# A change to a kernel

A Trainium2 kernel in Tile. Each change is traced through the code before it is run; then its result is given, and at the end why.

## The inputs

From the reference program:

~~~python
kernel_name = 'mk_adj_ffn_d1_adj_256_a23c91'
def setup_inputs(seed: int = 0):
    np.random.seed(seed)
    _w = jnp.asarray
    def _rec_inputs():
        import jax
        import jax.numpy as jnp
        _gk = jax.random.key(seed)
        x = -0.000929 + 1 * jax.random.normal(jax.random.fold_in(_gk, 1), (4096, 256), jnp.float32)
        _w = (1.0 + jnp.arange(4096, dtype=jnp.float32)) ** -0.5
        _w = _w / _w.mean()
        _pij = jnp.clip(0.0078125 * _w[:, None] * _w[None, :], 0.0, 1.0)
        _a = jax.random.uniform(jax.random.fold_in(_gk, 2), (4096, 4096)) < _pij
        adj = _a.astype(jnp.int32)
        return x, adj
    x, adj = _rec_inputs()
    def _L0_gnn_setup():
        import jax, jax.numpy as jnp
        import numpy as np
        N, IN_DIM, OUT_DIM, HEADS = (4096, 256, 256, 4)
        HEAD_DIM = OUT_DIM // HEADS
        NEG_INF = -9000000000000000.0
        LN_EPS = 1e-05
        key = jax.random.key(seed)
        ks = jax.random.split(key, 8)
        x = jax.random.normal(ks[0], (N, IN_DIM), dtype=jnp.float32)
        adj = jax.random.randint(ks[1], (N, N), 0, 2, dtype=jnp.int32)
        W = jax.random.normal(ks[2], (HEADS, IN_DIM, HEAD_DIM), dtype=jnp.float32) * (1.0 / np.sqrt(IN_DIM))
        a1 = jax.random.normal(ks[3], (HEADS, HEAD_DIM), dtype=jnp.float32) * (1.0 / np.sqrt(2 * HEAD_DIM))
        a2 = jax.random.normal(ks[4], (HEADS, HEAD_DIM), dtype=jnp.float32) * (1.0 / np.sqrt(2 * HEAD_DIM))
        Wr = jax.random.normal(ks[5], (IN_DIM, OUT_DIM), dtype=jnp.float32) * (1.0 / np.sqrt(IN_DIM))
        br = jax.random.normal(ks[6], (OUT_DIM,), dtype=jnp.float32) * 0.01
        gamma = jnp.ones((OUT_DIM,), dtype=jnp.float32)
        beta = jnp.zeros((OUT_DIM,), dtype=jnp.float32)
        return {'x': x, 'adj': adj, 'W': W, 'a1': a1, 'a2': a2, 'Wr': Wr, 'br': br, 'gamma': gamma, 'beta': beta}
    _L0_gnn_all = _L0_gnn_setup()
    _L0_gnn_in = {k: v for k, v in _L0_gnn_all.items() if k in ('W', 'a1', 'a2', 'Wr', 'br', 'gamma', 'beta', )}
    del _L0_gnn_all
    def _L0_ffn_setup():
        import jax, jax.numpy as jnp
        import numpy as np
        TOP_K = 2
        key = jax.random.key(seed)
        ks = jax.random.split(key, 4)
        B, L, D, H, E = (8, 4096, 256, 1024, 8)
        s = 0.02
        return {'x': jax.random.normal(ks[0], (B, L, D), jnp.float32), 'Wg': jax.random.normal(ks[1], (D, E), jnp.float32) * s, 'bg': jnp.zeros((E,), jnp.float32), 'W1': jax.random.normal(ks[2], (E, D, H), jnp.float32) * s, 'b1': jnp.zeros((E, H), jnp.float32), 'W2': jax.random.normal(ks[3], (E, H, D), jnp.float32) * s, 'b2': jnp.zeros((E, D), jnp.float32)}
    _L0_ffn_all = _L0_ffn_setup()
    _L0_ffn_in = {k: v for k, v in _L0_ffn_all.items() if k in ('Wg', 'bg', 'W1', 'b1', 'W2', 'b2', )}
    del _L0_ffn_all
    return {
        "x": x,
        "adj": adj,
        "L0_gnn_W": _L0_gnn_in["W"],
        "L0_gnn_a1": _L0_gnn_in["a1"],
        "L0_gnn_a2": _L0_gnn_in["a2"],
        "L0_gnn_Wr": _L0_gnn_in["Wr"],
        "L0_gnn_br": _L0_gnn_in["br"],
        "L0_gnn_gamma": _L0_gnn_in["gamma"],
        "L0_gnn_beta": _L0_gnn_in["beta"],
        "L0_ffn_Wg": _L0_ffn_in["Wg"],
        "L0_ffn_bg": _L0_ffn_in["bg"],
        "L0_ffn_W1": _L0_ffn_in["W1"],
        "L0_ffn_b1": _L0_ffn_in["b1"],
        "L0_ffn_W2": _L0_ffn_in["W2"],
        "L0_ffn_b2": _L0_ffn_in["b2"],
    }
~~~

## The kernel

This version passes the check below. Parts that the changes do not touch are left out, as marked.

~~~python
from contextlib import ExitStack
import concourse.bass as bass
import concourse.tile as tile
from concourse import bass_isa, mybir
from concourse._compat import with_exitstack
from concourse.bass import ts
from concourse.masks import make_identity
F32 = mybir.dt.float32
I32 = mybir.dt.int32
BF16 = mybir.dt.bfloat16
AF = mybir.ActivationFunctionType
OP = mybir.AluOpType
AX = mybir.AxisListType
PSUM = bass.MemoryType.PSUM
P = 128
EPS = 1e-5
SLOPE = 0.2
SPREAD = 40.0
BIG = 1e30
TINY = 1e-27
CH = 110
NCH = 3
TT = CH * NCH
LIST = 14 * TT
def over_partitions(vec, n):
    return bass.AP(tensor=vec.tensor, offset=vec.offset, ap=[[0, P], [1, n]])
# ... lines 27 to 46 left out
):
    nc = tc.nc
    N, D = x.shape
    H, _, K = W.shape
    E, _, F = W1.shape
    NT = N // P
    DC = D // P
    FC = F // P
    B = 512
    NB = N // B
    HB = 2
    R = HB * B
    NR = N // R
    EARLY = -(-(2 * (N - R) - E * (TT - 1)) // TT)
    LATE = (2 * N + E * (TT - 1)) // TT - EARLY
    SURE = 17
    KT = -(-N // TT)
    LAG = 6
    W_1, W_2, ID, FIRST, RW = D, D + 1, D + 2, D + 3, D + 4
    TB = B // P
    HK = H * K
    Q = 32
    const = ctx.enter_context(tc.tile_pool(name="const", bufs=1))
    small = ctx.enter_context(tc.tile_pool(name="small", bufs=3))
    ident = const.tile([P, P], F32)
    make_identity(nc, ident)
    lists = nc.dram_tensor("lists", [E * LIST, RW], F32, kind="Internal").ap()
    parts = nc.dram_tensor("parts", [H, N], F32, kind="Internal").ap()
    residual = nc.dram_tensor("residual", [N, D], F32, kind="Internal").ap()
    wg = const.tile([P, DC, Q], F32)
    nc.vector.memset(wg, 0.0)
    nc.scalar.dma_start(wg[:, :, :E], Wg.rearrange("(c p) e -> p c e", p=P))
    bgb = const.tile([P, E], F32)
    nc.scalar.dma_start(bgb, over_partitions(bg, E))
    def numbers(name, shape, pattern, base=0, step=0):
        t = const.tile(shape, F32, name=name)
        nc.gpsimd.iota(
            t, pattern=pattern, base=base, channel_multiplier=step,
            allow_small_or_imprecise_dtypes=True,
        )
        return t
    order = numbers("order", [P, E], [[-1, E]], base=E)
    token = numbers("token", [P, NT], [[P, NT]], step=1)
    filled = numbers("filled", [P, E], [[LIST, E]])
    starts = numbers("starts", [P, E], [[LIST, E]])
    ahead = numbers("ahead", [P, P], [[1, P]], step=-1)
    before = const.tile([P, P], BF16)
    nc.vector.tensor_scalar(before, ahead, 0.0, None, op0=OP.is_gt)
    all1 = const.tile([P, P], BF16)
    nc.vector.memset(all1, 1.0)
    steps = numbers("steps", [P, KT], [[TT, KT]])
    num = numbers("num", [P, LATE], [[1, LATE]])
    inside = numbers("inside", [CH, NCH], [[CH, NCH]], step=1)
    across = numbers("across", [P, CH], [[1, CH]])
    token16 = const.tile([P, 2], BF16)
    nc.vector.tensor_copy(token16, token[:, :2])
    others = const.tile([CH, E], F32)
    def rows_of(mat, b):
        return mat[ts(b, B), :].rearrange("(t p) d -> p t d", p=P)
    def rstd_of(var, n, part=1.0):
        v = small.tile([P, n], F32, tag="v", name="v")
        nc.vector.tensor_scalar(v, var, part, EPS, op0=OP.mult, op1=OP.add)
        s = small.tile([P, n], F32, tag="s", name="s")
        nc.scalar.activation(s, v, AF.Sqrt)
        r = small.tile([P, n], F32, tag="r", name="r")
        nc.vector.reciprocal(r, s)
        q = small.tile([P, n], F32, tag="q", name="q")
# ... lines 114 to 118 left out
    def mean_rstd(src):
        mv = small.tile([P, TB, 2], F32, tag="mv", name="mv")
        for t in range(TB):
            st = small.tile([P, 6], F32, tag="st", name="st")
            nc.vector.bn_stats(st, src[:, t, :])
            nc.vector.bn_aggr(mv[:, t, :], st)
        return mv, rstd_of(mv[:, :, 1], TB)
    def sums_of(name):
        return small.tile([P, TB], F32, tag=name, name=name)
    def spread(src, total, junk):
        off = sums_of("off")
        nc.vector.tensor_scalar(off, total, -1.0 / D, None, op0=OP.mult)
        square = sums_of("square")
        for t in range(TB):
            nc.scalar.activation(
                junk[:, t, :], src[:, t, :], AF.Square, bias=off[:, t : t + 1],
                accum_out=square[:, t : t + 1],
            )
        return off, square
    moe = ctx.enter_context(tc.tile_pool(name="moe", bufs=1))
    fin = ctx.enter_context(tc.tile_pool(name="fin", bufs=1))
    ps = ctx.enter_context(tc.tile_pool(name="ps", bufs=1, space=PSUM))
    gam = fin.tile([P, D], F32)
    bet = fin.tile([P, D], F32)
    hbar = fin.tile([P, H // 2], F32)
    home = [fin]
    def large(name):
        return home[0].tile([P, TB, D], F32, tag="large", name=name, bufs=3)
    def first_large(name):
        return fin.tile([P, TB, D], F32, tag="first", name=name, bufs=2)
    def loaded(name):
        return fin.tile([P, TB, D], F32, tag="loaded", name=name, bufs=2)
    def residuals(name):
        return fin.tile([P, TB, D], F32, tag="residual", name=name, bufs=1)
    def bank(shape, name):
        return ps.tile(shape, F32, tag="bank", name=name, bufs=3)
    tiny = fin.tile([P, 1], F32)
    nc.vector.memset(tiny, TINY)
    xr0 = moe.tile([CH, NCH, RW], F32)
    w10 = moe.tile([P, DC, F], F32)
    b1r = moe.tile([E * FC, P], F32)
    nc.gpsimd.dma_start(b1r, b1.rearrange("e (c p) -> (e c) p", p=P))
    b2r = moe.tile([E * DC, P], F32)
    nc.gpsimd.dma_start(b2r, b2.rearrange("e (c p) -> (e c) p", p=P))
    bT = moe.tile([P, FC + DC, E], F32)
    def turn_biases():
        pb = bank([P, E * FC + E * DC], "pb")
        nc.tensor.transpose(pb[:, : E * FC], b1r, ident[: E * FC, : E * FC])
        nc.tensor.transpose(pb[:, E * FC :], b2r, ident[: E * DC, : E * DC])
        nc.vector.tensor_copy(
            bT[:, :FC], pb[:, : E * FC].rearrange("p (e f) -> p f e", e=E)
        )
        nc.vector.tensor_copy(
            bT[:, FC:], pb[:, E * FC :].rearrange("p (e f) -> p f e", e=E)
        )
    plans = [moe]
    def moe_tile(name, shape, dtype=F32):
        return plans[0].tile(shape, dtype, name=name, bufs=1)
    def tables(tag, width):
        return {
            "expert": moe_tile(f"expert{tag}", [P, width]),
            "mark": moe_tile(f"mark{tag}", [P, width]),
            "own": moe_tile(f"own{tag}", [P, width, E]),
            "place": moe_tile(f"place{tag}", [P, width]),
            "rows": moe_tile(f"rows{tag}", [P, width]),
            "float": moe_tile(f"float{tag}", [P, 2, width]),
            "int": moe_tile(f"int{tag}", [P, 2, width], I32),
            "past": moe_tile(f"past{tag}", [P, width, E]),
            "upto": moe_tile(f"upto{tag}", [P, E]),
        }
    def whole(name, n, least):
        more = moe_tile(f"more{name}", [P, E, KT])
        less = moe_tile(f"less{name}", [P, E])
        nc.vector.tensor_scalar(less, n, least, None, op0=OP.subtract)
        nc.vector.tensor_tensor(
            more, less.unsqueeze(2).to_broadcast([P, E, KT]),
            steps.unsqueeze(1).to_broadcast([P, E, KT]), OP.is_gt,
        )
        tiles = moe_tile(f"tiles{name}", [P, E])
        nc.vector.tensor_reduce(tiles, more, AX.X, OP.add)
        return tiles
    def plan(t, width, n, tiles, used):
        wide = [P, width, E]
        upto, past, own, place = t["upto"], t["past"], t["own"], t["place"]
        nc.vector.tensor_copy(upto, tiles)
        for e in range(1, E):
            nc.vector.tensor_tensor(
                upto[:, e : e + 1], upto[:, e : e + 1], upto[:, e - 1 : e], OP.add
            )
        nc.vector.tensor_tensor(
            past, upto.unsqueeze(1).to_broadcast(wide),
            num[:, :width].unsqueeze(2).to_broadcast(wide), OP.is_le,
        )
        nc.vector.tensor_reduce(t["expert"], past, AX.X, OP.add)
        nc.vector.tensor_tensor(past, past, tiles.unsqueeze(1).to_broadcast(wide), OP.mult)
        nc.vector.tensor_reduce(place, past, AX.X, OP.add)
        nc.vector.tensor_tensor(place, num[:, :width], place, OP.subtract)
        nc.vector.tensor_scalar(
            t["mark"], t["expert"], -1.0, float(E), op0=OP.mult, op1=OP.add
        )
        nc.vector.tensor_tensor(
            own, t["mark"].unsqueeze(2).to_broadcast(wide),
            order.unsqueeze(1).to_broadcast(wide), OP.is_equal,
        )
        if used is not None:
            nc.vector.tensor_tensor(
                past, own, used.unsqueeze(1).to_broadcast(wide), OP.mult
            )
            nc.vector.tensor_reduce(t["rows"], past, AX.X, OP.add)
            nc.vector.tensor_tensor(place, place, t["rows"], OP.add)
        nc.vector.tensor_scalar(place, place, float(TT), None, op0=OP.mult)
        nc.vector.tensor_tensor(past, own, n.unsqueeze(1).to_broadcast(wide), OP.mult)
        nc.vector.tensor_reduce(t["rows"], past, AX.X, OP.add)
        nc.vector.tensor_tensor(t["rows"], t["rows"], place, OP.subtract)
        table = t["float"]
        nc.vector.tensor_scalar(table[:, 0], t["expert"], float(E - 1), None, op0=OP.min)
        nc.vector.scalar_tensor_tensor(
            table[:, 1], t["expert"], float(LIST), place, op0=OP.mult, op1=OP.add
        )
        nc.vector.tensor_scalar(
            table[:, 1], table[:, 1], filled[:, E - 1 :], None, op0=OP.min
        )
        nc.vector.tensor_copy(t["int"], table)
        return t
    early, rest = tables("e", EARLY), {}
    used = moe_tile("used", [P, E])
    count = moe_tile("count", [P, 1], I32)
    def plan_early():
        n = moe_tile("ne", [P, E])
        nc.vector.tensor_tensor(n, filled, starts, OP.subtract)
        tiles = whole("e", n, TT - 0.5)
        plan(early, EARLY, n, tiles, None)
        nc.vector.tensor_tensor(used, early["upto"], tiles, OP.subtract)
        nc.vector.tensor_scalar(used, used, -1.0, float(EARLY), op0=OP.mult, op1=OP.add)
        nc.vector.tensor_scalar(used, used, 0.0, None, op0=OP.max)
        nc.vector.tensor_tensor(used, used, tiles, OP.min)
    def plan_rest():
        plans[0] = work
        rest.update(tables("r", LATE))
        n = moe_tile("nr", [P, E])
        nc.vector.tensor_tensor(n, filled, starts, OP.subtract)
        left = moe_tile("left", [P, E])
        nc.vector.scalar_tensor_tensor(
            left, used, -float(TT), n, op0=OP.mult, op1=OP.add
        )
        tiles = whole("r", left, 0.0)
        plan(rest, LATE, n, tiles, used)
        nc.vector.tensor_copy(count, rest["upto"][:, E - 1 :])
        wide = [CH, LATE, E]
        spare = moe_tile("spare", [CH, LATE, NCH])
        nc.vector.tensor_copy(spare, inside[:, 0:1].unsqueeze(2).to_broadcast(spare.shape))
        theirs = moe_tile("theirs", [CH, LATE])
        nc.vector.tensor_tensor(
            rest["past"][:CH], rest["own"][:CH], others.unsqueeze(1).to_broadcast(wide), OP.mult
        )
        nc.vector.tensor_reduce(theirs, rest["past"][:CH], AX.X, OP.add)
        nc.vector.tensor_scalar(theirs, theirs, inside[:, 0:1], None, op0=OP.subtract)
        new = moe_tile("new", [CH, LATE])
        nc.vector.tensor_scalar(new, rest["place"][:CH], 0.0, None, op0=OP.is_equal)
        nc.vector.scalar_tensor_tensor(
            new, rest["expert"][:CH], float(E), new, op0=OP.is_lt, op1=OP.mult
        )
        nc.vector.tensor_tensor(theirs, theirs, new, OP.mult)
        nc.vector.tensor_tensor(spare[:, :, 0], spare[:, :, 0], theirs, OP.add)
        zeros = moe_tile("zeros", [CH, NCH * RW])
        nc.gpsimd.memset(zeros, 0.0)
        ends = moe_tile("ends", [1, E], I32)
        nc.vector.tensor_copy(ends, filled[0:1, :])
        for e in range(E):
            end = nc.values_load(
                ends[0:1, e : e + 1], engines=[mybir.EngineType.Pool],
                min_val=e * LIST, max_val=e * LIST + N,
                skip_runtime_bounds_check_because="a list holds each token at most once",
            )
            nc.gpsimd.dma_start(
                lists[bass.ds(end, TT), :].rearrange("(p c) d -> p (c d)", p=CH), zeros
            )
        rest["spare"] = spare
    why = "the table holds nothing else"
    def entry(t, row, i, top):
        return nc.values_load(
            t["int"][0:1, row, i : i + 1], engines=[mybir.EngineType.SP],
            min_val=0, max_val=top, skip_runtime_bounds_check_because=why,
        )
    def load_rows_of(t, i, xr):
        first = entry(t, 1, i, E * LIST - TT)
        nc.sync.dma_start(
            xr, lists[bass.ds(first, TT), :].rearrange("(c p) d -> p c d", p=CH)
        )
    def load_first(t, i, w1):
        e = entry(t, 0, i, E - 1)
        nc.sync.dma_start(w1, W1[bass.ds(e, 1)].rearrange("o (c p) f -> p (o c) f", p=P))
    with ExitStack() as layer:
        gat = layer.enter_context(tc.tile_pool(name="gat", bufs=1))
        wall = gat.tile([P, DC, HK + 2 * H], F32)
        wr = gat.tile([P, DC, D], F32)
        brm = gat.tile([P, D], F32)
        ab = large("ab").rearrange("p t d -> p (t d)")[:, : 2 * HK]
        ab = ab.rearrange("p (s k) -> p s k", s=2)
        for c in range(DC):
# ... lines 319 to 328 left out
        for c in range(DC):
            pr = large("wa").rearrange("p t d -> p (t d)")[:, : 2 * HK]
            pr = pr.rearrange("p (s k) -> p s k", s=2)
            nc.vector.tensor_tensor(
                pr, wall[:, c : c + 1, :HK].to_broadcast([P, 2, HK]), ab, OP.mult
            )
            nc.vector.tensor_reduce(
                wall[:, c, HK:], pr.rearrange("p s (h k) -> p (s h) k", h=H), AX.X, OP.add
            )
        nc.vector.tensor_scalar(brm, brm, -1.0, None, op0=OP.add)
        sq = gat.tile([P, H], F32)
        nc.vector.tensor_tensor(sq, wall[:, 0, HK : HK + H], wall[:, 0, HK : HK + H], OP.mult)
        for c in range(1, DC):
            s2 = gat.tile([P, H], F32, name=f"s2{c}")
# ... lines 343 to 346 left out
        long = gat.tile([P, H], F32)
        nc.gpsimd.partition_all_reduce(long, sq, P, bass_isa.ReduceOp.add)
        limit = gat.tile([P, H], F32)
        nc.scalar.activation(limit, long, AF.Sqrt, scale=1.01 * D)
        wide = gat.tile([P, 1], F32)
        nc.vector.tensor_reduce(wide, limit, AX.X, OP.max)
        flag = gat.tile([P, 1], I32)
        nc.vector.tensor_scalar(flag, wide, 0.5 * SPREAD, None, op0=OP.is_gt)
        ha = gat.tile([P, NT, HK], F32)
        unit = gat.tile([P, NT, H, HB + 1], F32)
        nc.gpsimd.memset(unit, 0.0)
        sums = gat.tile([P, DC, NB], F32)
        eb = gat.tile([P, NT, H], F32)
        acc = [
            [
                ps.tile([P, B], F32, tag=f"acc{half}{i}", name=f"acc{half}{i}")
# ... lines 363 to 366 left out
        den = ps.tile([P, B], F32, tag="den")
        nc.vector.memset(den, 0.0)
        turned = {}
        def norm_block(b):
            xb = loaded("xb")
            nc.sync.dma_start(xb, rows_of(x, b))
            mv, r = mean_rstd(xb)
            pt = [bank([P, B], f"pt{c}") for c in range(DC)]
            for t in range(TB):
                xn = fin.tile([P, D], F32, tag="xn", name="xn", bufs=2)
                nc.vector.tensor_scalar(
                    xn, xb[:, t, :], mv[:, t, 0:1], r[:, t : t + 1],
                    op0=OP.subtract, op1=OP.mult,
                )
                for c in range(DC):
                    nc.tensor.transpose(pt[c][:, ts(t, P)], xn[:, ts(c, P)], ident)
            xT = (first_large if b < 2 else large)("xT")
            xT = xT.rearrange("p t d -> p (t d)").rearrange("p (c i) -> p c i", c=DC)
            for c in range(DC):
                nc.scalar.activation(
                    xT[:, c, :], pt[c], AF.Copy, accum_out=sums[:, c, b : b + 1]
                )
            turned[b] = xT
        def project_block(b, apart):
            xT = turned[b]
            sc = small.tile([P, TB, 2 * H], F32, tag="sc", name="sc")
# ... lines 393 to 434 left out
            part = small.tile([P, H, TB], F32, tag="part", name="part")
# ... lines 436 to 445 left out
            sp = small.tile([H * TB, P], F32, tag="sp", name="sp")
# ... lines 447 to 451 left out
        def load_rows(er, b, n):
            src = parts[:, b * B : (b + n) * B]
            nc.scalar.dma_start(
                er,
                bass.AP(
                    tensor=src.tensor, offset=src.offset, ap=[[0, P], [N, H], [1, n * B]]
                ),
            )
        def mean_of_h():
            xm = small.tile([P, DC], F32, tag="xm", name="xm", bufs=1)
            nc.vector.tensor_reduce(xm, sums, AX.X, OP.add)
            nc.vector.tensor_scalar(xm, xm, 1.0 / N, None, op0=OP.mult)
            pm = bank([P, H // 2], "pm")
            for i in range(H // 2):
                for c in range(DC):
                    nc.tensor.matmul(
                        pm[:, i : i + 1], wall[:, c, ts(i, P)], xm[:, c : c + 1],
                        start=(c == 0), stop=(c == DC - 1),
                    )
            nc.vector.tensor_scalar(hbar, pm, TINY, None, op0=OP.mult)
        def load_adj(pool, rows, j, n, bufs):
            at = pool.tile([P, n, len(rows)], I32, tag="adj", name="adj", bufs=bufs)
            nc.sync.dma_start(
                at,
                adjT[j * P : (j + n) * P, rows.start : rows.stop].rearrange(
                    "(t p) i -> p t i", p=P
                ),
            )
            return at
        last = [None]
        def queue(ins):
            if last[0] is not None:
                tc.add_manual_dep(
                    ins.ins, last[0],
                    mybir.DependencyInfo(
                        mybir.DependencyClass.NoSync, mybir.DependencyReason.DATA
                    ),
                    reason="the order of the tiles in TensorE",
                )
            last[0] = ins.ins.name
        def sum_rows(w, j, halves):
            for half in halves:
                for h in (1, 0, 3, 2):
                    queue(nc.tensor.matmul(
                        acc[half][h // 2][ts(h % 2, K), :], ha[:, j, ts(h, K)], w[half][h],
                        start=(j == 0), stop=(j == NT - 1),
                    ))
        def sum_weights(w, j, halves):
            for half in halves:
                for h in reversed(range(H)):
                    queue(nc.tensor.matmul(
                        den[h * Q : h * Q + HB, :],
                        unit[:, j, h, 1 - half : 1 - half + HB], w[half][h],
                        start=(j == 0 and half == 0), stop=(j == NT - 1 and half == HB - 1),
                    ))
        def attend(w, j, halves):
            for add in (sum_rows, sum_weights) if j % 2 == 0 else (sum_weights, sum_rows):
                add(w, j, halves)
        def route_block(b, y, total, junk):
# ... lines 511 to 514 left out
            xe = fin.tile([P, TB, RW], F32, tag="xe", name="xe", bufs=2)
# ... lines 516 to 527 left out
            yield
            pl = bank([P, P], "pl")
            for c in range(DC):
                for t in range(TB):
# ... lines 532 to 535 left out
            lT = small.tile([P, P], F32, tag="lT", name="lT", bufs=1)
            nc.scalar.copy(lT, pl)
            pg = bank([P, TB, Q], "pg")
            nc.tensor.transpose(pg.rearrange("p t q -> p (t q)"), lT, ident)
            full = [P, TB, E]
            lg = small.tile(full, F32, tag="lg", name="lg")
            nc.vector.tensor_tensor(
                lg, pg[:, :, :E], bgb.unsqueeze(1).to_broadcast(full), OP.add
            )
            yield
            oh = small.tile([P, 2, TB, E], F32, tag="oh", name="oh")
            m = small.tile([P, 2, TB], F32, tag="mm", name="mm")
            for k in range(2):
                nc.vector.tensor_reduce(m[:, k, :], lg, AX.X, OP.max)
                o = oh[:, k]
                nc.vector.tensor_tensor(
                    o, lg, m[:, k, :].unsqueeze(2).to_broadcast(full), OP.is_equal
                )
                nc.vector.tensor_tensor(o, o, order.unsqueeze(1).to_broadcast(full), OP.mult)
                f = small.tile([P, TB], F32, tag="first", name="first")
                nc.vector.tensor_reduce(f, o, AX.X, OP.max)
                nc.vector.tensor_tensor(
                    o, o, f.unsqueeze(2).to_broadcast(full), OP.is_equal
                )
                if k == 0:
                    nc.vector.tensor_copy(xe[:, :, FIRST], f)
                    nc.vector.scalar_tensor_tensor(
                        lg, o, -BIG, lg, op0=OP.mult, op1=OP.add
                    )
            d = small.tile([P, TB], F32, tag="d", name="d")
            nc.vector.tensor_tensor(d, m[:, 1, :], m[:, 0, :], OP.subtract)
            p2 = small.tile([P, TB], F32, tag="p2", name="p2")
            nc.scalar.activation(p2, d, AF.Exp)
            p1 = small.tile([P, TB], F32, tag="p1", name="p1")
# ... lines 570 to 573 left out
            nc.vector.scalar_tensor_tensor(
                xe[:, :, ID], p1, 0.0, token[:, ts(b, TB)], op0=OP.mult, op1=OP.add
            )
            yield
            on = small.tile([P, TB + 1, E], BF16, tag="on", name="on")
            nc.vector.tensor_tensor(on[:, :TB], oh[:, 0], oh[:, 1], OP.add)
            nc.vector.memset(on[:, TB], 0.0)
            pk = bank([P, TB + 1, E], "pk")
            nc.tensor.matmul(pk, before, on, start=True, stop=False)
            for t in range(TB):
                nc.tensor.matmul(
                    pk[:, t + 1 :, :], all1,
                    on[:, t : t + 1, :].to_broadcast([P, TB - t, E]),
                    start=False, stop=(t == TB - 1),
                )
            rank = small.tile(full, F32, tag="rank", name="rank")
            nc.vector.tensor_tensor(
                rank, pk[:, :TB], filled.unsqueeze(1).to_broadcast(full), OP.add
            )
            nc.vector.tensor_tensor(filled, filled, pk[:, TB], OP.add)
            nc.vector.tensor_tensor(
                oh, oh, rank.unsqueeze(1).to_broadcast([P, 2, TB, E]), OP.mult
            )
            pos = small.tile([P, 2, TB], F32, tag="pos", name="pos")
            nc.vector.tensor_reduce(pos, oh, AX.X, OP.add)
            at = small.tile([P, 2, TB], I32, tag="at", name="at")
            nc.vector.tensor_copy(at, pos)
            if b == 0:
                missed = small.tile([P, 2, E], F32, tag="missed", name="missed", bufs=1)
                nc.vector.tensor_tensor(
                    missed, rank[:, :2], starts.unsqueeze(1).to_broadcast([P, 2, E]),
                    OP.subtract,
                )
                nc.vector.scalar_tensor_tensor(
                    missed, on[:, :2], -BIG, missed, op0=OP.mult, op1=OP.add
                )
                nc.vector.tensor_tensor(
                    missed, token[:, :2].unsqueeze(2).to_broadcast([P, 2, E]), missed,
                    OP.subtract,
                )
                po = bank([CH, E], "po")
                hit = home[0].tile([P, 2, E, CH], BF16, tag="large", name="hit", bufs=3)
                for t in range(2):
                    nc.vector.tensor_tensor(
                        hit[:, t], across.unsqueeze(1).to_broadcast([P, E, CH]),
                        missed[:, t].unsqueeze(2).to_broadcast([P, E, CH]), OP.is_equal,
                    )
                for e in range(E):
                    for t in range(2):
                        nc.tensor.matmul(
                            po[:, e : e + 1], hit[:, t, e, :], token16[:, t : t + 1],
                            start=(t == 0), stop=(t == 1),
                        )
                nc.vector.tensor_copy(others, po)
            for t in range(TB):
                for k in range(2):
                    nc.gpsimd.indirect_dma_start(
                        lists, bass.IndirectOffsetOnAxis(ap=at[:, k, t : t + 1], axis=0),
                        xe[:, t, :], None,
                    )
        def finish_blocks(a):
            u = fin.tile([P, HB, H // 2, B], F32, tag="u", name="u", bufs=1)
            ud = fin.tile([P, B], F32, tag="ud", name="ud", bufs=1)
            for half in range(HB):
                for i in range(H // 2):
                    nc.scalar.activation(
                        u[:, half, i], acc[half][i], AF.Identity, bias=hbar[:, i : i + 1]
                    )
            nc.scalar.activation(ud, den, AF.Identity, bias=tiny)
            yield
            pd = bank([P, TB, H, Q], "pd")
            for t in range(TB):
                nc.tensor.transpose(
                    pd[:, t].rearrange("p h q -> p (h q)"), ud[:, ts(t, P)], ident
                )
            z = small.tile([P, TB, H, HB], F32, tag="z", name="z")
            nc.vector.reciprocal(z, pd[:, :, :, :HB])
            yield
            for half in range(HB):
                yield from finish_block(a * HB + half, u[:, half], z[:, :, :, half])
        def finish_block(b, u, z):
            xb = loaded("xf")
            nc.sync.dma_start(xb, rows_of(x, b))
            nc.gpsimd.tensor_tensor(
                xb, xb, bet.unsqueeze(1).to_broadcast([P, TB, D]), OP.add
            )
            rb = residuals("rb")
            nc.sync.dma_start(rb, rows_of(residual, b))
            y = large("y")
            for t in range(TB):
                if t % 2 == 0:
                    pt = bank([P, 2, HK], "ptr")
                for i in range(H // 2):
                    nc.tensor.transpose(pt[:, t % 2, ts(i, P)], u[:, i, ts(t, P)], ident)
# ... lines 668 to 672 left out
                if t % 2:
                    yield
            m = large("m")
            nc.scalar.activation(m, y, AF.Relu, scale=-1.0)
            nc.scalar.activation(m, m, AF.Exp, scale=-1.0)
# ... lines 678 to 693 left out
            total = sums_of("total")
            for t in range(TB):
                nc.vector.scalar_tensor_tensor(
                    y[:, t, :], y[:, t, :], r[:, t : t + 1], xb[:, t, :],
                    op0=OP.mult, op1=OP.add, accum_out=total[:, t : t + 1],
                )
            nc.gpsimd.dma_start(rows_of(out, b), y)
            yield from route_block(b, y, total, m)
        def first_tile():
            plan_early()
            load_rows_of(early, 0, xr0)
            load_first(early, 0, w10)
        norm_block(0)
        norm_block(1)
        turn_biases()
        general = nc.values_load(
            flag[0:1, 0:1], min_val=0, max_val=1,
            skip_runtime_bounds_check_because="a comparison gives 0 or 1",
        )
        last[0] = None
        with tc.If(general > 0) as chosen:
            with tc.tile_pool(name="gen", bufs=2) as work:
                home[0] = work
                full = [P, H, B]
                for b in range(NB):
                    if b > 1:
# ... lines 720 to 722 left out
                for b in range(NB):
                    mine = range(b * B, (b + 1) * B)
                    rows = work.tile(full, F32, tag="er", name="er", bufs=1)
                    load_rows(rows, b, 1)
                    top = work.tile(full, F32, tag="top", name="top", bufs=1)
                    nc.vector.memset(top, -BIG)
                    for j in range(NT):
                        if j % TB == 0:
                            at = load_adj(work, mine, j, TB, 2)
                        off = work.tile([P, B], F32, tag="off", name="off")
                        nc.vector.tensor_scalar(
                            off, at[:, j % TB, :], 0.0, -BIG, op0=OP.is_le, op1=OP.mult
                        )
                        for h in range(H):
# ... lines 737 to 740 left out
                    mx = work.tile(full, F32, tag="mx", name="mx", bufs=1)
                    nc.gpsimd.partition_all_reduce(mx, top, P, bass_isa.ReduceOp.max)
                    nc.vector.tensor_tensor(mx, mx, rows, OP.add)
                    nc.vector.scalar_tensor_tensor(
                        mx, mx, SLOPE, mx, op0=OP.mult, op1=OP.max
                    )
                    for j in range(NT):
                        if j % TB == 0:
                            at = load_adj(work, mine, j, TB, 2)
                        off = work.tile([P, B], F32, tag="off", name="off")
                        nc.vector.tensor_scalar(
                            off, at[:, j % TB, :], 0.0, -BIG, op0=OP.is_le, op1=OP.mult
                        )
                        w = work.tile(full, F32, tag="w", name="w", bufs=3)
                        for h in range(H):
                            nc.vector.tensor_scalar(
                                w[:, h, :], rows[:, h, :], eb[:, j, h : h + 1], None,
                                op0=OP.add,
                            )
                        nc.vector.scalar_tensor_tensor(
                            w, w, SLOPE, w, op0=OP.mult, op1=OP.max
                        )
                        nc.vector.tensor_tensor(w, w, mx, OP.subtract)
                        nc.vector.tensor_tensor(
                            w, w, off.unsqueeze(1).to_broadcast(full), OP.add
                        )
                        nc.scalar.activation(w, w, AF.Exp)
                        attend({b % HB: [w[:, h, :] for h in range(H)]}, j, [b % HB])
                    if b % HB == HB - 1 and b + 1 < NB:
                        for _ in finish_blocks(b // HB):
                            pass
                first_tile()
                home[0] = fin
        last[0] = None
        with chosen.Else():
            with tc.tile_pool(name="sep", bufs=2) as work:
                def load_mask(a, j):
                    at = load_adj(work, range(a * R, (a + 1) * R), j, 1, 3)
                    am = work.tile([P, R], BF16, tag="am", name="am", bufs=3)
                    nc.scalar.activation(am, at[:, 0], AF.Relu)
                    nc.scalar.activation(am, am, AF.Sign)
                    return am
                def rows_parts():
                    return work.tile([P, H, R], F32, tag="er", name="er", bufs=2)
                def weigh(er, am, j, halves):
                    here = slice(halves[0] * B, (halves[-1] + 1) * B)
                    w = [[] for half in range(HB)]
                    for h in range(H):
                        wh = work.tile([P, R], F32, tag="w", name="w", bufs=10)
                        nc.vector.scalar_tensor_tensor(
                            wh[:, here], er[:, h, here], eb[:, j, h : h + 1], am[:, here],
                            op0=OP.max, op1=OP.mult,
                        )
                        for half in range(HB):
                            w[half].append(wh[:, ts(half, B)])
                    return w
                both = list(range(HB))
# ... lines 798 to 832 left out
    work = ctx.enter_context(tc.tile_pool(name="ffn", bufs=2))
    early_rows = [xr0]
    def fetch(t, i):
        if t is early:
            xr = early_rows[i]
        else:
            xr = work.tile([CH, NCH, RW], F32, tag="xr", name="xr")
# ... lines 840 to 842 left out
        else:
            w1 = work.tile([P, DC, F], F32, tag="w1", name="w1")
            load_first(t, i, w1)
        e = entry(t, 0, i, E - 1)
        w2 = work.tile([P, FC, D], F32, tag="w2", name="w2")
        nc.sync.dma_start(w2, W2[bass.ds(e, 1)].rearrange("o (c p) d -> p (o c) d", p=P))
        spread = [P, FC + DC, E]
        bo = work.tile(spread, F32, tag="bo", name="bo")
        nc.vector.tensor_tensor(
            bo, bT, t["own"][:, i, :].unsqueeze(1).to_broadcast(spread), OP.mult
        )
        bias = work.tile([P, FC + DC], F32, tag="bias", name="bias", bufs=3)
        nc.vector.tensor_reduce(bias, bo, AX.X, OP.add)
        ids = work.tile([CH, NCH], I32, tag="ids", name="ids", bufs=LAG + 2)
        if t is early:
            nc.vector.tensor_copy(ids, xr[:, :, ID])
        else:
            no = work.tile([CH, NCH], F32, tag="no", name="no")
            nc.vector.scalar_tensor_tensor(
                no, inside, t["rows"][:CH, i : i + 1], t["spare"][:, i, :],
                op0=OP.is_ge, op1=OP.mult,
            )
            nc.vector.tensor_tensor(ids, no, xr[:, :, ID], OP.add)
        mark = t["mark"][:CH, i : i + 1]
        one = work.tile([CH, NCH], F32, tag="one", name="one")
        nc.vector.scalar_tensor_tensor(
            one, xr[:, :, FIRST], mark, xr[:, :, W_1], op0=OP.is_equal, op1=OP.mult
        )
        share = work.tile([CH, NCH], F32, tag="share", name="share", bufs=LAG + 2)
# ... lines 872 to 876 left out
    def turn(job):
        xr = job[0]
        xT = work.tile([P, DC, TT], F32, tag="xT", name="xT")
        for c in range(DC):
            pt = bank([P, TT], "pt")
            for k in range(NCH):
                nc.tensor.transpose(
                    pt[:, ts(k, CH)], xr[:, k, ts(c, P)], ident[:CH, :CH]
# ... lines 885 to 891 left out
    def up(job, xT, meanwhile=lambda: None):
        hT = work.tile([P, FC, TT], F32, tag="hT", name="hT")
        for f in range(FC):
            ph = ps.tile([P, TT], F32, tag=("acc00", "acc01", "acc10")[turns[0] % 3], name="ph")
# ... lines 896 to 905 left out
    def down(job, hT):
        yT = work.tile([P, DC, TT], F32, tag="yT", name="yT")
        for c in range(DC):
            py = ps.tile([P, TT], F32, tag=("acc11", "den")[c % 2], name="py")
# ... lines 910 to 912 left out
                    start=(f == 0), stop=(f == FC - 1),
                )
            nc.vector.tensor_scalar(
                yT[:, c, :], py, job[3][:, FC + c : FC + c + 1], None, op0=OP.add
            )
        return yT
    def scatter(job, o, k):
        nc.gpsimd.indirect_dma_start(
            out, bass.IndirectOffsetOnAxis(ap=job[4][:, k : k + 1], axis=0),
            o[:, k, :], None, compute_op=OP.add,
        )
    def give(job, yT):
        o = work.tile([CH, NCH, D], F32, tag="o", name="o", bufs=LAG)
        for k in range(NCH):
            po = bank([CH, D], "po")
            for c in range(DC):
                nc.tensor.transpose(po[:, ts(c, P)], yT[:, c, ts(k, CH)], ident)
            nc.vector.tensor_scalar(
                o[:, k, :], po, job[5][:, k : k + 1], None, op0=OP.mult
            )
            scatter(job, o, k)
    def down_and_give(job, hT, b2s):
        o = work.tile([CH, NCH, D], F32, tag="o", name="o", bufs=LAG)
        for k in range(NCH):
            po = bank([CH, D], "po")
            for f in range(FC):
                nc.tensor.matmul(
                    po, hT[:, f, ts(k, CH)], job[2][:, f, :],
                    start=(f == 0), stop=(f == FC - 1),
                )
            nc.vector.scalar_tensor_tensor(
                o[:, k, :], po, job[5][:, k : k + 1], b2s[:, k, :],
                op0=OP.mult, op1=OP.add,
            )
            scatter(job, o, k)
    ending = finish_blocks(NR - 1)
    next(ending)
    done = [False]
    def between():
        for _ in range(2):
            if not done[0] and next(ending, "end") == "end":
                done[0] = True
                plan_rest()
    todo = [(early, i) for i in range(EARLY)] + [(rest, i) for i in range(SURE)]
    b2b = work.tile([CH, D], F32, bufs=1)
    b2s = work.tile([CH, NCH, D], F32, bufs=1)
    job = fetch(*todo[0])
    for i in range(1, EARLY):
        xr = work.tile([CH, NCH, RW], F32, tag="early", name="early", bufs=EARLY - 1)
        load_rows_of(early, i, xr)
        early_rows.append(xr)
    xT = turn(job)
    made = None
    for i in range(len(todo)):
# ... lines 967 to 969 left out
        if i == EARLY + 2:
            e = entry(rest, 0, SURE - 1, E - 1)
            nc.sync.dma_start(b2b, b2[bass.ds(e, 1)].to_broadcast([CH, D]))
        hT = up(job, xT, (lambda: give(*made)) if made else (lambda: None))
        between()
        if final:
            for k in range(NCH):
                nc.vector.tensor_scalar(
                    b2s[:, k, :], b2b, job[5][:, k : k + 1], None, op0=OP.mult
# ... lines 979 to 985 left out
    tiles = nc.values_load(
        count[0:1, 0:1], min_val=0, max_val=LATE,
        skip_runtime_bounds_check_because="no lists make more tiles",
    )
    with ExitStack() as nest:
        for i in range(SURE, LATE):
            nest.enter_context(tc.If(tiles > i))
            job = fetch(rest, i)
            give(job, down(job, up(job, turn(job))))
_INS = [
# ... lines 996 to 999 left out
def kernel(**inputs):
# ... lines 1001 to 1005 left out
    for name in _INS:
# ... lines 1007 to 1009 left out
        args.append(
            nc.dram_tensor(f"in_{name}", a.shape, mybir.dt.from_np(a.dtype), kind="ExternalInput").ap()
        )
    args.append(nc.dram_tensor("out_0", inputs["x"].shape, F32, kind="ExternalOutput").ap())
# ... lines 1014 to 1018 left out
~~~

## The check

Each version is built for the chip and then run in the instruction-level simulator with its race detector on. The run must end, and the outputs must be finite and agree with the reference within bounds. A version can fail by a data race, a semaphore race, a deadlock, NaN or inf, wrong values, a read of memory that it has not written, or a refusal by the build. The simulator fills memory that was never written with NaN and refuses most reads of bytes that still belong to an earlier tile. Tile gives a tile its slot at its first write; tiles of one tag take their slots in the order in which the code first writes them, while other ready work may be reordered; a deadlock over slots is found when the kernel is built.

## Change 1, to the kernel above

~~~diff
--- before.py
+++ after.py
@@ -98,8 +98,11 @@
     num = numbers("num", [P, LATE], [[1, LATE]])
     inside = numbers("inside", [CH, NCH], [[CH, NCH]], step=1)
     across = numbers("across", [P, CH], [[1, CH]])
-    token16 = const.tile([P, 2], BF16)
-    nc.vector.tensor_copy(token16, token[:, :2])
+    token16 = const.tile([P, TB, 2], BF16)
+    nc.vector.tensor_copy(token16[:, :, 0], token[:, :1].to_broadcast([P, TB]))
+    nc.vector.tensor_scalar(
+        token16[:, :, 1], token[:, :TB], token[:, :1], None, op0=OP.subtract
+    )
     others = const.tile([CH, E], F32)
     def rows_of(mat, b):
         return mat[ts(b, B), :].rearrange("(t p) d -> p t d", p=P)
@@ -265,8 +268,7 @@
         plan(rest, LATE, n, tiles, used)
         nc.vector.tensor_copy(count, rest["upto"][:, E - 1 :])
         wide = [CH, LATE, E]
-        spare = moe_tile("spare", [CH, LATE, NCH])
-        nc.vector.tensor_copy(spare, inside[:, 0:1].unsqueeze(2).to_broadcast(spare.shape))
+        spare = moe_tile("spare", [CH, LATE])
         theirs = moe_tile("theirs", [CH, LATE])
         nc.vector.tensor_tensor(
             rest["past"][:CH], rest["own"][:CH], others.unsqueeze(1).to_broadcast(wide), OP.mult
@@ -279,7 +281,7 @@
             new, rest["expert"][:CH], float(E), new, op0=OP.is_lt, op1=OP.mult
         )
         nc.vector.tensor_tensor(theirs, theirs, new, OP.mult)
-        nc.vector.tensor_tensor(spare[:, :, 0], spare[:, :, 0], theirs, OP.add)
+        nc.vector.tensor_scalar(spare, theirs, inside[:, 0:1], None, op0=OP.add)
         zeros = moe_tile("zeros", [CH, NCH * RW])
         nc.gpsimd.memset(zeros, 0.0)
         ends = moe_tile("ends", [1, E], I32)
@@ -294,6 +296,14 @@
                 lists[bass.ds(end, TT), :].rearrange("(p c) d -> p (c d)", p=CH), zeros
             )
         rest["spare"] = spare
+    stored = []
+    listed = []
+    def after(ins, other, reason):
+        tc.add_manual_dep(
+            ins, other.name,
+            mybir.DependencyInfo(mybir.DependencyClass.Sync, mybir.DependencyReason.DATA),
+            reason=reason,
+        )
     why = "the table holds nothing else"
     def entry(t, row, i, top):
         return nc.values_load(
@@ -302,9 +312,11 @@
         )
     def load_rows_of(t, i, xr):
         first = entry(t, 1, i, E * LIST - TT)
-        nc.sync.dma_start(
+        ins = nc.sync.dma_start(
             xr, lists[bass.ds(first, TT), :].rearrange("(c p) d -> p c d", p=CH)
-        )
+        ).ins
+        for i in listed:
+            after(ins, i, "rows of the tile")
     def load_first(t, i, w1):
         e = entry(t, 0, i, E - 1)
         nc.sync.dma_start(w1, W1[bass.ds(e, 1)].rearrange("o (c p) f -> p (o c) f", p=P))
@@ -599,38 +611,46 @@
             at = small.tile([P, 2, TB], I32, tag="at", name="at")
             nc.vector.tensor_copy(at, pos)
             if b == 0:
-                missed = small.tile([P, 2, E], F32, tag="missed", name="missed", bufs=1)
+                each = [P, TB, E]
+                missed = small.tile(each, F32, tag="missed", name="missed", bufs=1)
                 nc.vector.tensor_tensor(
-                    missed, rank[:, :2], starts.unsqueeze(1).to_broadcast([P, 2, E]),
+                    missed, rank, starts.unsqueeze(1).to_broadcast(each), OP.subtract
+                )
+                nc.vector.scalar_tensor_tensor(
+                    missed, on[:, :TB], -BIG, missed, op0=OP.mult, op1=OP.add
+                )
+                nc.vector.tensor_tensor(
+                    missed, token[:, :TB].unsqueeze(2).to_broadcast(each), missed,
                     OP.subtract,
                 )
-                nc.vector.scalar_tensor_tensor(
-                    missed, on[:, :2], -BIG, missed, op0=OP.mult, op1=OP.add
-                )
-                nc.vector.tensor_tensor(
-                    missed, token[:, :2].unsqueeze(2).to_broadcast([P, 2, E]), missed,
-                    OP.subtract,
-                )
-                po = bank([CH, E], "po")
-                hit = home[0].tile([P, 2, E, CH], BF16, tag="large", name="hit", bufs=3)
-                for t in range(2):
+                po = bank([CH, E, 2], "po")
+                hits = []
+                for t in range(TB):
+                    if t % 2 == 0:
+                        hit = home[0].tile(
+                            [P, 2, E, CH], BF16, tag="large", name="hit", bufs=3
+                        )
                     nc.vector.tensor_tensor(
-                        hit[:, t], across.unsqueeze(1).to_broadcast([P, E, CH]),
+                        hit[:, t % 2], across.unsqueeze(1).to_broadcast([P, E, CH]),
                         missed[:, t].unsqueeze(2).to_broadcast([P, E, CH]), OP.is_equal,
                     )
+                    hits.append(hit[:, t % 2])
                 for e in range(E):
-                    for t in range(2):
+                    for t in range(TB):
                         nc.tensor.matmul(
-                            po[:, e : e + 1], hit[:, t, e, :], token16[:, t : t + 1],
-                            start=(t == 0), stop=(t == 1),
+                            po[:, e], hits[t][:, e, :], token16[:, t],
+                            start=(t == 0), stop=(t == TB - 1),
                         )
-                nc.vector.tensor_copy(others, po)
+                nc.vector.tensor_reduce(others, po, AX.X, OP.add)
             for t in range(TB):
                 for k in range(2):
-                    nc.gpsimd.indirect_dma_start(
+                    ins = nc.gpsimd.indirect_dma_start(
                         lists, bass.IndirectOffsetOnAxis(ap=at[:, k, t : t + 1], axis=0),
                         xe[:, t, :], None,
-                    )
+                    ).ins
+                    for i in listed:
+                        tc.declare_no_dep(ins, i.name, reason="other places of the lists")
+                    listed.append(ins)
         def finish_blocks(a):
             u = fin.tile([P, HB, H // 2, B], F32, tag="u", name="u", bufs=1)
             ud = fin.tile([P, B], F32, tag="ud", name="ud", bufs=1)
@@ -697,12 +717,16 @@
                     y[:, t, :], y[:, t, :], r[:, t : t + 1], xb[:, t, :],
                     op0=OP.mult, op1=OP.add, accum_out=total[:, t : t + 1],
                 )
-            nc.gpsimd.dma_start(rows_of(out, b), y)
+            stored.append(nc.gpsimd.dma_start(rows_of(out, b), y).ins)
             yield from route_block(b, y, total, m)
         def first_tile():
             plan_early()
             load_rows_of(early, 0, xr0)
             load_first(early, 0, w10)
+        def fresh():
+            last[0] = None
+            stored.clear()
+            listed.clear()
         norm_block(0)
         norm_block(1)
         turn_biases()
@@ -710,7 +734,7 @@
             flag[0:1, 0:1], min_val=0, max_val=1,
             skip_runtime_bounds_check_because="a comparison gives 0 or 1",
         )
-        last[0] = None
+        fresh()
         with tc.If(general > 0) as chosen:
             with tc.tile_pool(name="gen", bufs=2) as work:
                 home[0] = work
@@ -771,7 +795,7 @@
                             pass
                 first_tile()
                 home[0] = fin
-        last[0] = None
+        fresh()
         with chosen.Else():
             with tc.tile_pool(name="sep", bufs=2) as work:
                 def load_mask(a, j):
@@ -859,7 +883,8 @@
         else:
             no = work.tile([CH, NCH], F32, tag="no", name="no")
             nc.vector.scalar_tensor_tensor(
-                no, inside, t["rows"][:CH, i : i + 1], t["spare"][:, i, :],
+                no, inside, t["rows"][:CH, i : i + 1],
+                t["spare"][:, i : i + 1].to_broadcast([CH, NCH]),
                 op0=OP.is_ge, op1=OP.mult,
             )
             nc.vector.tensor_tensor(ids, no, xr[:, :, ID], OP.add)
@@ -916,11 +941,19 @@
                 yT[:, c, :], py, job[3][:, FC + c : FC + c + 1], None, op0=OP.add
             )
         return yT
+    given = [[], []]
     def scatter(job, o, k):
-        nc.gpsimd.indirect_dma_start(
+        if k == 0:
+            given[:] = [given[1], []]
+        ins = nc.gpsimd.indirect_dma_start(
             out, bass.IndirectOffsetOnAxis(ap=job[4][:, k : k + 1], axis=0),
             o[:, k, :], None, compute_op=OP.add,
-        )
+        ).ins
+        for i in given[1]:
+            tc.declare_no_dep(ins, i.name, reason="other rows of the result")
+        for i in given[0] + stored:
+            after(ins, i, "rows of the tile ahead")
+        given[1].append(ins)
     def give(job, yT):
         o = work.tile([CH, NCH, D], F32, tag="o", name="o", bufs=LAG)
         for k in range(NCH):
@@ -945,6 +978,7 @@
                 op0=OP.mult, op1=OP.add,
             )
             scatter(job, o, k)
+    fresh()
     ending = finish_blocks(NR - 1)
     next(ending)
     done = [False]
~~~

### Trace

1. The hunks, in order.
- `token16` becomes bf16 `[P, TB, 2]` = [128, 4, 2]: column 0 holds p, column 1 holds 128t.
- `spare` shrinks from `[CH, LATE, NCH]` to `[CH, LATE]` and is written once as `theirs + inside[:, 0:1]`.
- New Python lists `stored` and `listed`, and `after`, a Sync manual edge.
- `load_rows_of`: the read of `lists` waits on every DMA in `listed`.
- `route_block`, b == 0: `missed` is [128, 4, 8], `po` is [110, 8, 2] under tag "bank", two `hit` tiles under "large", four matmuls per expert, a reduce into `others`.
- The scatters into `lists` drop their edges to one another.
- The store of `y` to `out` is recorded in `stored`.
- `fresh()` clears both lists before the If, before the Else and before `ending`.
- `fetch` broadcasts `spare[:, i]` over the three chunks.
- `scatter` drops the edges within one job and adds edges to the previous job and to `stored`.

2. Constants. N=4096, R=1024, TT=330. EARLY = ceil((6144 − 8·329)/330) = ceil(3512/330) = 11. LATE = 10824//330 − 11 = 21. LIST = 4620, above 4096 + 330.

3. `token16`. Is it exact in bf16? p ≤ 127 and 0, 128, 256, 384 are all exact, while 257 alone would not be, which the split avoids. `token[:, :1]` is an fp32 pointer scalar that starts on partition 0 like the input. Both columns are written before the matmul reads them. `token` comes from a GpSimd iota on a tracked tile.

4. `others`. For a token not routed to e, `rank − starts` counts earlier routed tokens of block 0, because `filled` equals `starts` when `rank` is formed. Token minus that count is its index among the unrouted tokens. A routed token gets +1e30 and matches no value of `across`. So `hit[p, t, e, c]` is 1 for exactly one (p, t) per c, provided expert e misses at least 110 of 512 tokens. The mean load is 128 of 512, which leaves about 384. The sum of the two columns is p + 128t, the token id, at most 511.

5. PSUM `po`. It is 16 fp32 per partition, inside one bank. Group e = 0 writes columns 0–1 with start at t = 0 and stop at t = 3. Group e = 7 writes columns 14–15. The Trainium skill, "PSUM — Partial Sum Buffer", states that a first matmul clears bits and not data, and that matmuls complete in program order. Each group closes before the next starts, so earlier sums survive. The operands are bf16 and bf16, with lhsT [128, 110] and rhs [128, 2]. The reduce has a single PSUM input.

6. Slots of "large", bufs=3. A `hit` is 2·8·110·2 = 3520 bytes, under the 4096 of the tag. Both hits are live together, since the e loop is outermost. Can three slots hold them? `y` and `m` (passed as `junk`) were allocated earlier. Their printed readers precede the hits and do not depend on them. The lines of `route_block` that build `xe` are left out. After the hits, `route_block` reads only `at` and `xe`. The `wa` and `ab` tiles belong to setup. Freeing `y` or `m` therefore needs nothing from the second hit, and no slot cycle shows.

7. Scatters into `lists`. The removed waits are the write-after-write edges among these DMAs. Are the rows disjoint? Position = `filled[e]` + rank is distinct per (token, expert). `filled` advances by `pk[:, TB]` each block, and the two picks of a token name different experts. With the chain gone, a reader could be left ordered only behind the last writer. `load_rows_of` closes that with `after(ins, i, "rows of the tile")` for every entry. The loop reuses `i` only after `entry` has consumed it.

8. Coverage after `fresh()`. Blocks 0–5 are routed inside the If or Else, which Tile schedules as a unit, and `fresh()` before the Else keeps the manual edges from crossing arms. After the last `fresh()`, `listed` gathers the 16 DMAs of blocks 6 and 7. The early loads 1–10 are traced after one `next(ending)`, when `listed` is empty. They read whole tiles below the block-5 fill. The later scatters keep their automatic edges to those reads. Rest loads are traced after `plan_rest` and see all 16.

9. Zeros in `plan_rest`. `end` = final `filled[e]`, so rows end..end+329 lie past every scattered row. These DMAs carry no `declare_no_dep`, so the rest loads stay ordered behind them as later readers of `lists`.

10. `ids` with the broadcast `spare`. Pad rows read id 0 from the zeros, so a pad row at (p, k) gets id `spare[p, i]`.
- Tile with `place` > 0: `new` = 0 and the id is p, 0..109, now in all three chunks. Before, the first copy also gave p to all chunks.
- Tile with `place` = 0: the id is now `others[p, e]` in all chunks. Before, chunks 1 and 2 used p.

Within one DMA (fixed k) can a pad id equal a real id? For `place` = 0 the pad ids are tokens not routed to e. For `place` ≥ 330 the real tokens have list index ≥ 330. Ranks rise with token order, so those ids are ≥ 330 > 109. Each DMA keeps unique indices.

11. `scatter`, within one job. The three accumulating DMAs are now unordered. Real rows are distinct across chunks and, by step 10, distinct from pad targets. Pad rows do repeat: with `rows` = 50, partitions 50–109 of chunk 0 and all of chunks 1 and 2 are pads, so `out[spare[60]]` is a target three times. The Trainium skill, "DMA: Bandwidth & Descriptors", warns that an accumulate beside another write of the same bytes can lose one. The pad rows of `xr` are zeros, including W_1, W_2 and FIRST, so `one` = 0. The rest of `share` is left out. Each unordered add rewrites the same value plus a pad addend, and no real addend lands on those rows in this job. A partial tile with fewer than 220 rows makes this overlap, and `declare_no_dep` names exactly these pairs.

12. `scatter`, across jobs. Job 0: `given` = [[], []]. Job 1, k = 0: `given[0]` holds job 0's three DMAs, and each new DMA waits on all three. Job n waits on job n−1, which waited on job n−2, so the order is transitive. `stored` holds the stores of blocks 6 and 7 as they are traced. A store traced after a scatter keeps its automatic edge. In the nested Ifs the edges point to instructions of enclosing blocks, which always run first. All manual edges point backward in trace order, so they form no cycle.

13. Weighing. Values, PSUM use, slots and space show no fault. The riskiest new access is the repeated pad row of `out` across the three unordered scatters of a job. It carries no real contribution, thanks to the `others` extension and the `spare` broadcast. Its ordering is waived by `tc.declare_no_dep(ins, i.name, reason="other rows of the result")`, while real overlaps are closed by `after(ins, i, "rows of the tile ahead")`. The Trainium skill does not say whether the race detector honours that waiver. A data race report there is the main alternative, and the forecast is a pass.

Verdict before the run: it passes the check (chance of passing: 57 in 100).

### Result

The version failed with a data race.

~~~text
RaceCondition: Single-core race (core 0)
READ(out_0) without proper synchronization with prior op WRITE(out_0) that updates DMASW6_49 to 272, but this READ only waited on DMASW6_49 >= 256. Both are SDMA packets (numbered per (queue, engine) ring, over the whole run, in the order their producers registered them): prior is packet #134 on SWDGE queue 0 (qPoolDynamic) engine 1; current is packet #135 on SWDGE queue 0 (qPoolDynamic) engine 1: same ring (engine 1), but no packet from #134 up to (not including) #135 carries DMB, and a bit on the later packet itself orders nothing before it. Remedy: DMB on the earlier packet (or one between  [cut]
Prior Instruction I-16659 :  PL DMACopy wait:S[DVE_49]>=4282 out=[dt.float32@out_0_set:[[256, 4096], [1, 256]]] in=[dt.float32@o_16652_set:[[768, 110], [1, 256]], dt.int32@ids_16404_set:[[3, 110], [1, 1]], R[Pool_last_index_16657]] queue=qPoolDynamic mode=Copy oob_is_err=True cce_op=AluOpType.add single_packet=False ant_dge_precooked=False  update:S[DMASW6_49]+=16
Current Instruction I-16666 :  PL DMACopy wait:S[DVE_49]>=4283 out=[dt.float32@out_0_set:[[256, 4096], [1, 256]]] in=[dt.float32@o_16652_set+256:[[768, 110], [1, 256]], dt.int32@ids_16404_set+1:[[3, 110], [1, 1]], R[Pool_last_index_16664]] queue=qPoolDynamic mode=Copy oob_is_err=True cce_op=AluOpType.add single_packet=False ant_dge_precooked=False  update:S[DMASW7_49]+=16
Current Ins
~~~

## Trying a fix

Step 11 found it: I-16659 and I-16666 are scatters k = 0 and k = 1 of one `o`; the later read waits only for DMASW6_49 >= 256, not 272. Ordering is waived, so `spare` must name distinct targets over all three chunks, zero addends included.

~~~diff
--- before.py
+++ after.py
@@ -98,5 +98,5 @@
     num = numbers("num", [P, LATE], [[1, LATE]])
     inside = numbers("inside", [CH, NCH], [[CH, NCH]], step=1)
-    across = numbers("across", [P, CH], [[1, CH]])
+    across = numbers("across", [P, CH], [[-1, CH]], base=TT - 1)
     token16 = const.tile([P, TB, 2], BF16)
     nc.vector.tensor_copy(token16[:, :, 0], token[:, :1].to_broadcast([P, TB]))
@@ -104,5 +104,5 @@
         token16[:, :, 1], token[:, :TB], token[:, :1], None, op0=OP.subtract
     )
-    others = const.tile([CH, E], F32)
+    others = const.tile([CH, NCH, E], F32)
     def rows_of(mat, b):
         return mat[ts(b, B), :].rearrange("(t p) d -> p t d", p=P)
@@ -269,11 +269,5 @@
         nc.vector.tensor_copy(count, rest["upto"][:, E - 1 :])
         wide = [CH, LATE, E]
-        spare = moe_tile("spare", [CH, LATE])
-        theirs = moe_tile("theirs", [CH, LATE])
-        nc.vector.tensor_tensor(
-            rest["past"][:CH], rest["own"][:CH], others.unsqueeze(1).to_broadcast(wide), OP.mult
-        )
-        nc.vector.tensor_reduce(theirs, rest["past"][:CH], AX.X, OP.add)
-        nc.vector.tensor_scalar(theirs, theirs, inside[:, 0:1], None, op0=OP.subtract)
+        spare = moe_tile("spare", [CH, LATE, NCH])
         new = moe_tile("new", [CH, LATE])
         nc.vector.tensor_scalar(new, rest["place"][:CH], 0.0, None, op0=OP.is_equal)
@@ -281,6 +275,18 @@
             new, rest["expert"][:CH], float(E), new, op0=OP.is_lt, op1=OP.mult
         )
-        nc.vector.tensor_tensor(theirs, theirs, new, OP.mult)
-        nc.vector.tensor_scalar(spare, theirs, inside[:, 0:1], None, op0=OP.add)
+        for k in range(NCH):
+            nc.vector.tensor_tensor(
+                rest["past"][:CH], rest["own"][:CH],
+                others[:, k].unsqueeze(1).to_broadcast(wide), OP.mult,
+            )
+            theirs = spare[:, :, k]
+            nc.vector.tensor_reduce(theirs, rest["past"][:CH], AX.X, OP.add)
+            nc.vector.tensor_scalar(
+                theirs, theirs, inside[:, k : k + 1], None, op0=OP.subtract
+            )
+            nc.vector.tensor_tensor(theirs, theirs, new, OP.mult)
+            nc.vector.tensor_scalar(
+                theirs, theirs, inside[:, k : k + 1], None, op0=OP.add
+            )
         zeros = moe_tile("zeros", [CH, NCH * RW])
         nc.gpsimd.memset(zeros, 0.0)
@@ -624,22 +630,25 @@
                     OP.subtract,
                 )
-                po = bank([CH, E, 2], "po")
-                hits = []
-                for t in range(TB):
-                    if t % 2 == 0:
-                        hit = home[0].tile(
-                            [P, 2, E, CH], BF16, tag="large", name="hit", bufs=3
+                po = bank([CH, NCH, E, 2], "po")
+                for k in range(NCH):
+                    hits = []
+                    for t in range(TB):
+                        if t % 2 == 0:
+                            hit = home[0].tile(
+                                [P, 2, E, CH], BF16, tag="large", name="hit", bufs=3
+                            )
+                        nc.vector.scalar_tensor_tensor(
+                            hit[:, t % 2], across.unsqueeze(1).to_broadcast([P, E, CH]),
+                            -float(k * CH),
+                            missed[:, t].unsqueeze(2).to_broadcast([P, E, CH]),
+                            op0=OP.add, op1=OP.is_equal,
                         )
-                    nc.vector.tensor_tensor(
-                        hit[:, t % 2], across.unsqueeze(1).to_broadcast([P, E, CH]),
-                        missed[:, t].unsqueeze(2).to_broadcast([P, E, CH]), OP.is_equal,
-                    )
-                    hits.append(hit[:, t % 2])
-                for e in range(E):
-                    for t in range(TB):
-                        nc.tensor.matmul(
-                            po[:, e], hits[t][:, e, :], token16[:, t],
-                            start=(t == 0), stop=(t == TB - 1),
-                        )
+                        hits.append(hit[:, t % 2])
+                    for e in range(E):
+                        for t in range(TB):
+                            nc.tensor.matmul(
+                                po[:, k, e], hits[t][:, e, :], token16[:, t],
+                                start=(t == 0), stop=(t == TB - 1),
+                            )
                 nc.vector.tensor_reduce(others, po, AX.X, OP.add)
             for t in range(TB):
@@ -885,5 +894,5 @@
             nc.vector.scalar_tensor_tensor(
                 no, inside, t["rows"][:CH, i : i + 1],
-                t["spare"][:, i : i + 1].to_broadcast([CH, NCH]),
+                t["spare"][:, i, :],
                 op0=OP.is_ge, op1=OP.mult,
             )
~~~

Later tiles use pad ids 0 to 329, below their real ids. A first tile with n < 330 rows needs 330 - n unrouted ids; block 0 holds at least 512 - n, and counting slots backwards reaches only the first 330 - n. New risks: six `hit` tiles rotate through three slots in order, `po` takes 48 fp32 words, and `others` grows by 64 bytes while `theirs` loses its tile. A further waived pair, hidden so far, is the main remaining doubt. Chance of passing: 82 in 100.

The patched version passed the check.

The pass bears out the overlap as the fault, and the patch cures it: the targets of one job's three scatters differ, and no edge returns. It keeps every waiver of the change, but it takes back the smaller `spare`, which again has a column for each chunk. Block 0 now builds six `hit` tiles instead of two and issues 96 matmuls instead of 32. Whether this input reaches the reversed order for a first tile under 330 rows is not shown. The patched version was not run on a chip.

## Why change 1 failed

A waived dependency between two accesses that write is sound only if they share no bytes, pad rows included, or if something else orders them. The rule comes from the message, and the Trainium skill, "DMA: Bandwidth & Descriptors", agrees: a shared queue does not order two DMAs; the completion semaphore does. Before the change `spare` already gave p to chunks 1 and 2, and the plain `scatter` was protected by Tile's automatic edge on `out`.

On a chip (not run) one addition could be lost, but likely only a zero: pad rows are added into real rows, and `after(ins, i, "rows of the tile ahead")` keeps other jobs apart. Likely only the checker objects.

The trace in hindsight. Step 11 found the overlap, "`out[spare[60]]` is a target three times", and then closed on value: "Each unordered add rewrites the same value plus a pad addend". Step 13 left open whether the detector honours the waiver.

The unchecked assumption was that the declaration could excuse the pair at run time. It only removes a dependency, so nothing orders the two DMAs, whatever value they carry. The trace's own example disproves the reason `"other rows of the result"`. The same test of disjoint rows, made in step 7 for `lists`, holds there.

The threshold "fewer than 220 rows" fits chunks 1 and 2; the reported pair, chunks 0 and 1, needs fewer than 110.

To carry over. When a change drops the edge between indirect accumulating DMAs with `declare_no_dep`, check that their index sets are disjoint for pad rows as well as real rows, or that another wait still orders them. A shared row that nothing orders is a race for the checker even when the addend is zero.
